# Two expert-routed feed-forward layers around a gated linear attention

A Trainium2 kernel in raw Bass, and a series of changes to it. Each change is traced through the code, then its result is given.

Tokens are normalised, ranked by expert, scattered into sorted rows in DRAM and run through a routed feed-forward layer, then a gated linear attention, then a second routed layer. SP issues the plain loads, Pool computes starting values for the inverse roots and issues the indirect scatters, ACT does the activations and copies, PE the transposes and split fp16 products, and DVE the statistics, routing arithmetic and residual adds. The feed-forward loops run over 23 row tiles with rings for rows, weight blocks and outputs, and the attention loop runs ten turns over eight batches. Everything is written per engine with explicit semaphores: each DMA adds 16, each compute signal normally adds 1, and many dependent DVE instructions wait on `dve_step`.

## The inputs

The reference program's inputs, by name, type and shape:

~~~text
L0_attn_x: float32 [8, 256, 128]
L0_attn_Wq: float32 [128, 128]
L0_attn_bq: float32 [128]
L0_attn_Wk: float32 [128, 128]
L0_attn_bk: float32 [128]
L0_attn_Wv: float32 [128, 128]
L0_attn_bv: float32 [128]
L0_attn_Wg: float32 [128, 128]
L0_attn_bg: float32 [128]
L0_attn_Wo: float32 [128, 128]
L0_attn_bo: float32 [128]
L0_ffn_wr: float32 [128]
L0_ffn_br: float32 []
L0_ffn_W1: float32 [8, 128, 512]
L0_ffn_b1: float32 [8, 512]
L0_ffn_W2: float32 [8, 512, 128]
L0_ffn_b2: float32 [8, 128]
~~~

## The kernel

This version passes the check below. Parts that the changes do not touch are left out, as marked.

~~~python
from contextlib import ExitStack
import numpy as np
import concourse.bass as bass
from concourse import mybir
FP32, FP16, BF16 = mybir.dt.float32, mybir.dt.float16, mybir.dt.bfloat16
I32, U32 = mybir.dt.int32, mybir.dt.uint32
ALU = mybir.AluOpType
ACT = mybir.ActivationFunctionType
AX = mybir.AxisListType
P = 128
B, S, D = 8, 256, 128
E, F = 8, 512
TOKENS = B * S
TT = TOKENS // P
FC = F // P
NX = TT - 1
NT = E + NX
HT = TT // 2
PARTS = ((0, 0, TT), (1, 0, HT), (1, HT, TT))
PER_BATCH = S // P
HEAD = 8
EPS = 1e-5
GROUPS = 4
GT = TT // GROUPS
ID, ROW, WIDE = D, D + 4, D + 4 + D
WIDTH = (ROW, WIDE)
NSCALE = 4096.0
WTOP = 2.0 ** 14
HSCALE = 2.0 ** -19
HUNIT = HSCALE * NSCALE
HALF = F // 2
W1H, W1L, W2H, W2L = (k * F for k in range(4))
B1, B2, BLOCK = 4 * HALF, 4 * HALF + FC, 4 * HALF + FC + D
STAGED = 2 * E * F // BLOCK
SPARED = 7 * TT * D // 2 // BLOCK
RING = STAGED + SPARED
XIN = 15
FIRST_ROWS = 10
YB = 10
AHEAD = 2
def build(nc, x_d, wq_d, bq_d, wk_d, bk_d, wv_d, bv_d, wg_d, bg_d, wo_d, bo_d,
          wr_d, br_d, w1_d, b1_d, w2_d, b2_d, out_d, sorted_d, y_d):
    ctx = ExitStack()
    with ctx:
        def sb(name, shape, dt=FP32):
            return ctx.enter_context(nc.sbuf_tensor(name, shape, dt))
        def ps(name, shape, dt=FP32):
            return ctx.enter_context(nc.psum_tensor(name, shape, dt))
        def sem(name):
            return ctx.enter_context(nc.semaphore(name))
        def fp16_view(t, n):
            return t[:].rearrange("p n w -> p (n w)").bitcast(FP16).rearrange("p (n w) -> p n w", n=n)
# ... lines 53 to 123 left out
        q_ps, g_ps = bank[1][:, 0:S], bank[7][:, 0:S]
        kv_ps = bank[2][:].rearrange("p (t a n) -> p t a n", t=PER_BATCH, a=2)
        kvh_ps = bank[3][:, 0:P]
        at_ps = bank[4][:, 0:S]
        o_ps = bank[5][:, 0:S].rearrange("p (t n) -> p t n", t=PER_BATCH)
        x_in = [sem(f"x_in{i}") for i in range(GROUPS)]
        y_in = [sem(f"y_in{i}") for i in range(GROUPS)]
        route_in, b1_in, b2_in, w_in, wa_in = sem("route_in"), sem("b1_in"), sem("b2_in"), [[sem(f"w{i}_in{k}") for k in range(E // 2)] for i in (1, 2)], sem("wa_in")
        empty_set, filled = sem("empty_set"), [sem(f"filled{f}") for f in range(2)]
        consts_done, dve_step, pool_step = sem("consts_done"), sem("dve_step"), sem("pool_step")
        b1_turned, summed, wmax_ready, wmax_turned = sem("b1_turned"), sem("summed"), sem("wmax_ready"), sem("wmax_turned")
        wdiag_ready, wmax_spread, scales = sem("wdiag_ready"), sem("wmax_spread"), sem("scales")
        bias_ready, w_high, w_low, wa_ready = sem("bias_ready"), sem("w_high"), sem("w_low"), sem("wa_ready")
        var_ready, pow_ready, rstd_ready = sem("var_ready"), sem("pow_ready"), sem("rstd_ready")
        row_high, row_low = sem("row_high"), [sem(f"row_low{p}") for p in range(len(PARTS))]
        dispatched = [sem(f"dispatched{p}") for p in range(len(PARTS))]
        onehot_ready, ranked, routed = sem("onehot_ready"), sem("ranked"), sem("routed")
        L = [{n: sem(f"f{f}_{n}") for n in ("xt_done", "xt_copied", "h_done", "relu_done", "y_added",
                                            "hh_done", "hl_done", "y_done", "y_evac")}
             for f in range(2)]
        xin_ready = [sem(f"xin_ready{u}") for u in range(XIN)]
        block_ready = [sem(f"block_ready{u}") for u in range(RING)]
        stored = [sem(f"stored{u}") for u in range(YB)]
        x1_ready, x1bo_ready, normed = sem("x1_ready"), sem("x1bo_ready"), sem("normed")
        n2_high, n2_low, nt_done, nt_copied = sem("n2_high"), sem("n2_low"), sem("nt_done"), sem("nt_copied")
        q_done, g_done, kv_done = sem("q_done"), sem("g_done"), sem("kv_done")
        qe_ready, qm_ready, q_ready, g_ready = sem("qe_ready"), sem("qm_ready"), sem("q_ready"), sem("g_ready")
        kv1_ready, ke_ready, k_ready = sem("kv1_ready"), sem("ke_ready"), sem("k_ready")
        kvh_done, kvm_ready, at_done, gated_ready = sem("kvh_done"), sem("kvm_ready"), sem("at_done"), sem("gated_ready")
        o_done, x2_ready = sem("o_done"), sem("x2_ready")
        block = ctx.enter_context(nc.Block())
        x_v = x_d.rearrange("b (h p) d -> p (b h) d", p=P)
        out_v = out_d.rearrange("b (h p) d -> p (b h) d", p=P)
        group = lambda i: slice(GT * i, GT * i + GT)
        NORM1 = [(0, 2), (2, 2), (4, 4), (8, 4), (12, 4)]
        ROOTS = [(0, 0, TT)] + [(1, t, m) for t, m in NORM1] \
            + [(2, 0, HT), (2, HT, HT - PER_BATCH), (2, TT - PER_BATCH, PER_BATCH)]
        FIRST1, FIRST2 = 1, 1 + len(NORM1)
        norm1_of = lambda t: next(g for g, (t0, m) in enumerate(NORM1) if t0 <= t < t0 + m)
        TURNS = B + 2
        HALF_TURN = B // 2 + 2
        def tile_weights(t):
            if t < E:
# ... lines 167 to 169 left out
        def moved(f, k, total, places):
            return 16 * (f * len(range(k % places, total, places)) + k // places + 1)
        @block.sync
        def _(sp):
            for i in range(GROUPS):
                sp.dma_start(xres[:, group(i), :], x_v[:, group(i), :]).then_inc(x_in[i], 16)
                if i == 0:
                    sp.dma_start(wrb[:], wr_d.rearrange("(a n) -> a n", a=1).to_broadcast([P, D])).then_inc(route_in, 16)
                    sp.dma_start(brb[:], br_d.to_broadcast([P, 1])).then_inc(route_in, 16)
            sp.wait_ge(empty_set, 1)
            fill = lambda f: sp.dma_start(sorted_d[f].rearrange("(p k) w -> p k w", p=P),
                                          empty_row[:, 0:WIDTH[f]].rearrange("p (a w) -> p a w", a=1).to_broadcast(
                                              [P, NT, WIDTH[f]])
                                          ).then_inc(filled[f], 16)
            fill(0)
            sp.dma_start(b1raw[:], b1_d.rearrange("e (c p) -> (e c) p", p=P)).then_inc(b1_in, 16)
            for e in range(0, E, 2):
                sp.dma_start(w1[:, e:e + 2, :], w1_d[e:e + 2].rearrange("e p f -> p e f")).then_inc(w_in[0][e // 2], 16)
            for e in range(0, E, 2):
                sp.dma_start(w2[:, e:e + 2, :].rearrange("p e (c d) -> p e c d", c=FC),
                             w2_d[e:e + 2].rearrange("e (c p) d -> p e c d", p=P)).then_inc(w_in[1][e // 2], 16)
            for i, w in enumerate((wq_d, wg_d, wk_d, wv_d)):
                sp.dma_start(wa[:, i, :], w).then_inc(wa_in, 16)
            sp.dma_start(b2raw[:].rearrange("p e d -> p (e d)"),
                         b2_d.rearrange("(a e) d -> a (e d)", a=1).to_broadcast([P, E * D])).then_inc(b2_in, 16)
            sp.dma_start(wo[:], wo_d).then_inc(wa_in, 16)
            for i, b in enumerate((bq_d, bg_d)):
                sp.dma_start(bqg[:, i:i + 1], b.rearrange("(n a) -> n a", a=1)).then_inc(wa_in, 16)
            for i, b in enumerate((bk_d, bv_d)):
                sp.dma_start(bkv[:, i, :], b.rearrange("(a n) -> a n", a=1).to_broadcast([P, D])).then_inc(wa_in, 16)
            sp.dma_start(bob[:], bo_d.rearrange("(a n) -> a n", a=1).to_broadcast([P, D])).then_inc(wa_in, 16)
            def ffn_loads(f):
                s = L[f]
                def weights(x):
                    if x >= RING:
                        sp.wait_ge(s["y_evac"], E + x - RING + 1)
                    e = sp.value_load(te[0:1, f, x:x + 1], min_val=0, max_val=E - 1)
                    sp.dma_start(ring[x % RING], blocks[:, bass.ds(e, 1), :].rearrange("p a w -> p (a w)")
                                 ).then_inc(block_ready[x % RING], 16)
                def rows_in(t):
                    if t >= XIN:
                        sp.wait_ge(s["xt_done"], t - XIN + 1)
                        sp.wait_ge(stored[(t - XIN) % YB], moved(f, t - XIN, NT, YB))
                    sp.dma_start(xin[:, t % XIN, 0:WIDTH[f]], sorted_d[f][t * P:(t + 1) * P, :]).then_inc(xin_ready[t % XIN], 16)
                sp.wait_ge(routed, (1, 4)[f])
                early = 3 if f else 0
                for x in range(early):
                    weights(x)
                for p, (g, t0, t1) in enumerate(PARTS):
                    if g == f:
                        sp.wait_ge(dispatched[p], 16 * (t1 - t0))
                for t in range(FIRST_ROWS):
                    rows_in(t)
                if f == 0:
                    sp.wait_ge(w_low, E)
                t = FIRST_ROWS
                for x in range(early, NX):
                    weights(x)
                    if t < NT:
                        rows_in(t)
                        t += 1
                for t in range(t, NT):
                    rows_in(t)
                for t in range(NT - YB, NT):
                    sp.wait_ge(stored[t % YB], moved(f, t, NT, YB))
            ffn_loads(0)
            for i in range(GROUPS):
                sp.dma_start(yin[:, group(i), :], y_d.rearrange("(t p) d -> p t d", p=P)[:, group(i), :]
                             ).then_inc(y_in[i], 16)
            fill(1)
            ffn_loads(1)
        @block.gpsimd
        def _(pool):
            n = [0]
            G = nc.gpsimd
            def step(ins):
                n[0] += 1
                ins.then_inc(pool_step, 1)
                pool.wait_ge(pool_step, n[0])
# ... lines 249 to 274 left out
            def root(k):
                ln, t, m = ROOTS[k]
                pool.wait_ge(var_ready, k + 1)
                G.tensor_tensor(rs0[ln][:, t:t + m], var[ln][:, t:t + m], minus_half[:, t:t + m], ALU.pow
                                ).then_inc(pow_ready, 1)
            def row_lows(b):
                pool.wait_ge(row_high, B + b + 1)
                v = slice(PER_BATCH * b, PER_BATCH * (b + 1))
                G.tensor_tensor(rows16[:, v, D:2 * D], norm[:, v, :], rows16[:, v, 0:D],
                                ALU.subtract).then_inc(row_low[1], 1)
            def dispatch(p):
# ... lines 286 to 288 left out
                for j in range(t0, t1):
                    pool.wait_ge(row_low[p], (j - t0) // PER_BATCH + 1)
                    G.indirect_dma_start(
                        sorted_d[f], bass.IndirectOffsetOnAxis(ap=pos[:, j:j + 1].bitcast(U32), axis=0),
                        rows[:, j, 0:WIDTH[f]], None).then_inc(dispatched[p], 16)
            def collect(f, t):
                s, u = L[f], t % YB
                pool.wait_ge(s[("y_evac", "y_added")[f]], t + 1)
                G.indirect_dma_start(
                    (y_d, out_d.rearrange("b s d -> (b s) d"))[f],
                    bass.IndirectOffsetOnAxis(ap=xin[:, t % XIN, ID:ID + 1].bitcast(U32), axis=0),
                    ybuf[:, u, :], None, bounds_check=TOKENS - 1, oob_is_err=False).then_inc(stored[u], 16)
            def attention_lows(b):
                pool.wait_ge(n2_high, b + 1)
# ... lines 303 to 315 left out
            for i in range(TURNS):
                if i == HALF_TURN:
                    root(FIRST2)
                if i < B:
                    k = i % 2
                    pool.wait_ge(qe_ready, i + 1)
                    G.tensor_scalar(qm[:, k], qe[:, k], 1.0, None, ALU.min).then_inc(qm_ready, 1)
                    pool.wait_ge(qm_ready, i + 1)
                    if i >= 2:
# ... lines 325 to 346 left out
        def _(act):
            A = nc.scalar
            def normalise(ln, b, done):
                for j in range(PER_BATCH * b, PER_BATCH * (b + 1)):
                    ins = A.activation(norm[:, j, :], xres[:, j, :], ACT.Identity, bias=shift[ln][:, j:j + 1],
                                       scale=rstd[ln][:, j:j + 1])
                ins.then_inc(normed, 1)
                act.wait_ge(normed, done)
            def row_highs(f, b):
                normalise(2 * f, b, (2 * B if f else 0) + b + 1)
                v = slice(PER_BATCH * b, PER_BATCH * (b + 1))
                A.activation(rows16[:, v, 0:D], norm[:, v, :], ACT.Copy).then_inc(row_high, 1)
            def weight_sum(i, k):
                act.wait_ge(w_in[i][k], 16)
                n = 2 * F
                A.activation(h32[:].rearrange("p t c n -> p (t c n)")[:, 0:n],
                             (w1, w2)[i][:, 2 * k:2 * k + 2, :].rearrange("p e f -> p (e f)"), ACT.Abs,
                             accum_out=wsum[:, i, k:k + 1]).then_inc(summed, 1)
                act.wait_ge(summed, E // 2 * i + k + 1)
            def weight_highs(e):
                A.activation(blocks16[:, e:e + 2, W1H:W1H + F], w1[:, e:e + 2, :], ACT.Copy, scale=sup[:, 0:1])
                A.activation(blocks16[:, e:e + 2, W2H:W2H + F], w2[:, e:e + 2, :], ACT.Copy, scale=sup[:, 1:2]
                             ).then_inc(w_high, 2)
            weight_sum(0, 0)
            weight_sum(0, 1)
            act.wait_ge(rstd_ready, 1)
            for k, (i, c) in enumerate(((0, 2), (0, 3), (1, 0))):
                row_highs(0, k)
                weight_sum(i, c)
            for b in range(3, B):
                row_highs(0, b)
            act.wait_ge(scales, 1)
            for e in range(0, E, 2):
                weight_highs(e)
            def ffn(f):
                s = L[f]
                def copy_turned(t):
                    act.wait_ge(s["xt_done"], t + 1)
                    if t >= 3:
                        act.wait_ge(s["h_done"], t - 2)
                    A.activation(xt[:, t % 3], xt_ps[t % 2], ACT.Copy).then_inc(s["xt_copied"], 1)
                def hidden(t):
                    act.wait_ge(s["h_done"], t + 1)
                    if t >= 3:
                        act.wait_ge(s["hl_done"], t - 2)
                    _, w = tile_weights(t)
                    for c in range(FC):
                        ins = A.activation(h32[:, t % 3, c, :], h_ps[t % 3][:, c, :], ACT.Relu,
                                           bias=w[:, B1 + c:B1 + c + 1], scale=HSCALE)
                    ins.then_inc(s["relu_done"], 1)
                if f == 0:
                    act.wait_ge(bias_ready, 1)
                copy_turned(0)
                for t in range(AHEAD):
                    copy_turned(t + 1)
                    hidden(t)
                if f == 0:
                    A.activation(wah[:], wa[:], ACT.Copy, scale=sup[:, 2:3]).then_inc(w_high, 1)
                for t in range(NT):
                    if t + AHEAD + 1 < NT:
                        copy_turned(t + AHEAD + 1)
                    if t + AHEAD < NT:
                        hidden(t + AHEAD)
            def attention_highs(b):
                act.wait_ge(rstd_ready, FIRST1 + 1 + norm1_of(PER_BATCH * b))
                normalise(1, b, B + b + 1)
                if b >= 2:
                    act.wait_ge(nt_done, b - 1)
                A.activation(nh2[:, b % 2], norm[:, PER_BATCH * b:PER_BATCH * (b + 1), :], ACT.Copy
                             ).then_inc(n2_high, 1)
            def copy_batch(b):
                act.wait_ge(nt_done, b + 1)
                if b >= 2:
                    act.wait_ge(kv_done, b - 1)
                    act.wait_ge(g_done, b - 1)
                A.activation(nt_sb[:, b % 2], nt_ps, ACT.Copy).then_inc(nt_copied, 1)
            ffn(0)
            attention_highs(0)
            copy_batch(0)
            attention_highs(1)
            for i in range(TURNS):
                k = i % 2
                if i < B:
                    act.wait_ge(q_done, i + 1)
                    if i >= 2:
                        act.wait_ge(q_ready, i - 1)
                    A.activation(qe[:, k], q_ps, ACT.Exp, bias=bqg[:, 0:1], scale=ca[:, 0:1])
                    A.activation(qr[:, k], q_ps, ACT.Relu, bias=bqg[:, 0:1], scale=ca[:, 0:1]).then_inc(qe_ready, 1)
                if i + 1 < B:
                    copy_batch(i + 1)
                if i < B:
                    act.wait_ge(g_done, i + 1)
                    if i >= 2:
                        act.wait_ge(gated_ready, i - 1)
                    A.activation(gt[:, k], g_ps, ACT.Tanh, bias=bqg[:, 1:2], scale=cg[:, 0:1]).then_inc(g_ready, 1)
                    act.wait_ge(kv1_ready, i + 1)
                    if i >= 2:
                        act.wait_ge(k_ready, i - 1)
                    A.activation(ke[:, k], kv1[:, k, :, 0, :], ACT.Exp, bias=minus_one[:, 0:1]).then_inc(ke_ready, 1)
                if i + 2 < B:
                    attention_highs(i + 2)
                if i == HALF_TURN + 1:
                    act.wait_ge(rstd_ready, FIRST2 + 1)
                    row_highs(1, 0)
                if i == HALF_TURN + 2:
                    for b in range(1, B // 2):
                        row_highs(1, b)
            for b in range(B // 2, B):
                act.wait_ge(rstd_ready, FIRST2 + 2 + (b == B - 1))
                row_highs(1, b)
            ffn(1)
        @block.tensor
        def _(pe):
            MM, T = nc.tensor.matmul, nc.tensor.transpose
            def split_matmul(out, whi, wlo, xhi, xlo):
# ... lines 462 to 469 left out
            def ffn(f):
                s = L[f]
                def turn(t):
                    pe.wait_ge(xin_ready[t % XIN], moved(f, t, NT, XIN))
                    if t >= 2:
                        pe.wait_ge(s["xt_copied"], t - 1)
                    for a in range(2):
                        ins = T(xt_ps[t % 2][:, a, :], xin16[:, t % XIN, a * D:(a + 1) * D], ident16[:])
                    ins.then_inc(s["xt_done"], 1)
                def first(t):
                    w, _ = tile_weights(t)
                    pe.wait_ge(s["xt_copied"], t + 1)
                    if t >= 3:
                        pe.wait_ge(s["relu_done"], t - 2)
                    if t < E:
                        if f == 0:
                            pe.wait_ge(w_low, t + 1)
                    else:
                        x = t - E
                        pe.wait_ge(block_ready[x % RING], moved(f, x, NX, RING))
                    for c in range(FC):
                        hi, lo = (w[:, o + c * P:o + (c + 1) * P] for o in (W1H, W1L))
                        ins = split_matmul(h_ps[t % 3][:, c, :], hi, lo, xt[:, t % 3, 0, :], xt[:, t % 3, 1, :])
                    ins.then_inc(s["h_done"], 1)
                def second(t):
                    w, _ = tile_weights(t)
                    pe.wait_ge(s["hl_done"], t + 1)
                    if t >= 2:
                        pe.wait_ge(s["y_evac"], t - 1)
                    out = y_ps[t % 2]
                    for c in range(FC):
                        hi, lo = (w[:, o + c * D:o + (c + 1) * D] for o in (W2H, W2L))
                        MM(out, hh[:, t % 3, c, :], hi, start=(c == 0), stop=False)
                        MM(out, hh[:, t % 3, c, :], lo, start=False, stop=False)
                        ins = MM(out, hl[:, t % 3, c, :], hi, start=False, stop=(c == FC - 1))
                    ins.then_inc(s["y_done"], 1)
                turn(0)
                for t in range(AHEAD):
                    turn(t + 1)
                    first(t)
                for t in range(NT):
                    if t + AHEAD + 1 < NT:
                        turn(t + AHEAD + 1)
                    if t + AHEAD < NT:
                        first(t + AHEAD)
                    second(t)
# ... lines 516 to 533 left out
            def project(b):
                k = b % 2
                pe.wait_ge(nt_copied, b + 1)
                if b >= 1:
                    pe.wait_ge(qe_ready, b)
                split_matmul(q_ps, wah[:, 0, :], wal[:, 0, :], nt_sb[:, k, 0, :], nt_sb[:, k, 1, :]).then_inc(q_done, 1)
                if b >= 1:
                    pe.wait_ge(kv1_ready, b)
# ... lines 542 to 549 left out
                if b >= 1:
                    pe.wait_ge(g_ready, b)
                split_matmul(g_ps, wah[:, 1, :], wal[:, 1, :], nt_sb[:, k, 0, :], nt_sb[:, k, 1, :]).then_inc(g_done, 1)
            def keys_values(b):
                k = b % 2
# ... lines 555 to 593 left out
        def _(dve):
            n = [0]
            V = nc.vector
            def step(ins):
                n[0] += 1
                ins.then_inc(dve_step, 1)
                dve.wait_ge(dve_step, n[0])
            def signal(ins):
                n[0] += 1
                ins.then_inc(dve_step, 1)
                return n[0]
            def tile_stats(ln, t, m):
                for j in range(t, t + m):
                    ins = V.bn_stats(stats[ln][:, j, :], xres[:, j, :])
                return ins
            def tile_dots(t, m):
                for j in range(t, t + m):
                    ins = V.tensor_tensor_reduce(out=norm[:, j, :], in0=xres[:, j, :], in1=wrb[:], scale=1.0,
                                                 scalar=0.0, op0=ALU.mult, op1=ALU.add, accum_out=dots[:, j:j + 1])
                return ins
            def variance(ln, t, m):
                for j in range(t, t + m):
                    ins = V.bn_aggr(mv[ln][:, j, :], stats[ln][:, j, :])
                step(ins)
                V.tensor_scalar(var[ln][:, t:t + m], mv[ln][:, t:t + m, 1], EPS, None, ALU.add).then_inc(var_ready, 1)
                V.tensor_scalar(varh[ln][:, t:t + m], mv[ln][:, t:t + m, 1], EPS, -0.5 * NSCALE, ALU.add, ALU.mult)
            def inverse_root_levels(k):
                ln, t, m = ROOTS[k]
                v = slice(t, t + m)
                dve.wait_ge(pow_ready, k + 1)
                n = signal(V.tensor_tensor(rsq[ln][:, v], rs0[ln][:, v], rs0[ln][:, v], ALU.mult))
                yield
                dve.wait_ge(dve_step, n)
                n = signal(V.tensor_tensor(varh[ln][:, v], rsq[ln][:, v], varh[ln][:, v], ALU.mult))
                yield
                dve.wait_ge(dve_step, n)
                n = signal(V.scalar_tensor_tensor(rstd[ln][:, v], varh[ln][:, v], 1.5 * NSCALE, rs0[ln][:, v], ALU.add, ALU.mult))
                yield
                dve.wait_ge(dve_step, n)
                V.scalar_tensor_tensor(shift[ln][:, v], mv[ln][:, v, 0], -1.0, rstd[ln][:, v], ALU.mult, ALU.mult
                                       ).then_inc(rstd_ready, 1)
                yield
            def inverse_root(k):
                for _ in inverse_root_levels(k):
                    pass
            absmax = lambda out, a: V.tensor_reduce(out, a, AX.X, ALU.max, apply_absolute_value=True)
            def row_lows(f, b):
                dve.wait_ge(row_high, B * f + b + 1)
                v = slice(PER_BATCH * b, PER_BATCH * (b + 1))
                V.tensor_tensor(rows16[:, v, D:2 * D], norm[:, v, :], rows16[:, v, 0:D], ALU.subtract
                                ).then_inc(row_low[2 * f], 1)
# ... lines 645 to 649 left out
            def raw_key(p):
                f, t0, t1 = PARTS[p]
                v = slice(t0, t1)
                return V.scalar_tensor_tensor(key[:, v], mv[2 * f][:, v, 0], wrsum[:, 0:1], dots[:, v], ALU.mult, ALU.subtract)
            def route_experts(p):
                f, t0, t1 = PARTS[p]
                v, m = slice(t0, t1), t1 - t0
                n = signal(V.tensor_tensor(rgt[:, v], key[:, v], rstd[2 * f][:, v], ALU.mult))
                yield
                dve.wait_ge(dve_step, n)
                V.tensor_scalar(rki[:, v], rgt[:, v], -1.0 / NSCALE, brb[:, 0:1], ALU.mult, ALU.add)
                n = signal(V.tensor_scalar(rk[:, v], rgt[:, v], -1.0 / NSCALE, brb[:, 0:1], ALU.mult, ALU.add))
                yield
                dve.wait_ge(dve_step, n)
                n = signal(V.tensor_tensor(rgt[:, v], rki[:, v], rk[:, v], ALU.is_gt))
                yield
                dve.wait_ge(dve_step, n)
                n = signal(V.tensor_tensor(rfl[:, v], rki[:, v], rgt[:, v], ALU.subtract))
                yield
                dve.wait_ge(dve_step, n)
                n = signal(V.tensor_scalar(rex[:, v], rfl[:, v], E - 1, None, ALU.bitwise_and))
                yield
                dve.wait_ge(dve_step, n)
                V.tensor_tensor(by_expert(onehot, p), rex[:, v].rearrange("p (a t) -> p a t", a=1).to_broadcast([P, E, m]),
                                expert_no[:, :, 0:m], ALU.is_equal).then_inc(onehot_ready, 1)
                yield
# ... lines 676 to 730 left out
            def route_second(p):
                f, t0, t1 = PARTS[p]
                n, m = E * (t1 - t0), t1 - t0
                column = lambda a: a.rearrange("p (e o) -> p e o", o=1)
                dve.wait_ge(ranked, p + 1)
                V.tensor_tensor_scan(scan[:, 0:n], ones32[:, 0:n], r_ps[:, 1, 0:n], 0.0, ALU.mult, ALU.add)
                V.tensor_copy(tot[:, 0:n], r_ps[:, 1, 0:n])
                step(V.tensor_reduce(cnt2[:], by_expert(r_ps[:, 1], p), AX.X, ALU.add))
                V.tensor_tensor(rank_base0[:], cnt[:], by_expert(tot, p)[:, :, 0], ALU.add)
                V.tensor_tensor(slot1[:, 0:n], scan[:, 0:n], tot[:, 0:n], ALU.subtract)
                step(V.tensor_tensor(cnt3[:], cnt2[:], cnt[:], ALU.add))
                V.tensor_tensor(rank_base[:], by_expert(scan, p)[:, :, 0], rank_base0[:], ALU.subtract)
                V.tensor_tensor(rank[:, 0:n], slot1[:, 0:n], r_ps[:, 0, 0:n], ALU.add)
                step(V.tensor_scalar(cnti[:], cnt3[:], float(P), -1.0, ALU.max, ALU.add))
                V.tensor_tensor(by_expert(rank, p), by_expert(rank, p), spread(rank_base[:], p), ALU.subtract)
                step(V.tensor_scalar(extra2[:], cnti[:], 7, None, ALU.logical_shift_right))
                V.scalar_tensor_tensor(by_expert(beyond, p), by_expert(rank, p), float(P), spread(adj[:], p), ALU.is_ge, ALU.mult)
                step(V.tensor_tensor_scan(extra_end2[:], ones32[:, 0:E], extra2[:], 0.0, ALU.mult, ALU.add))
                V.tensor_tensor(by_expert(newer0, p), by_expert(rank, p), spread(newer_from[:], p), ALU.is_ge)
                step(V.tensor_tensor(adj2a[:], extra_end2[:], extra2[:], ALU.subtract))
                V.tensor_tensor(by_expert(slot0, p), by_expert(rank, p), first_slot[:, :, 0:m], ALU.add)
                step(V.scalar_tensor_tensor(adj2[:], adj2a[:], float(P), adj20[:], ALU.mult, ALU.add))
                V.tensor_tensor(slot1[:, 0:n], slot0[:, 0:n], beyond[:, 0:n], ALU.add)
                step(V.tensor_tensor(by_expert(newer, p), by_expert(newer0, p), spread(adj2[:], p), ALU.mult))
                step(V.tensor_tensor(slot2[:, 0:n], slot1[:, 0:n], newer[:, 0:n], ALU.add))
                V.tensor_tensor(added_end[:], extra_end2[:], end0[:], ALU.add)
                step(V.tensor_tensor(slot3[:, 0:n], slot2[:, 0:n], onehot[:, 0:n], ALU.mult))
                step(V.tensor_reduce(posf[:, 0:m], by_expert(slot3, p).rearrange("p e t -> p t e"), AX.X, ALU.add))
                V.tensor_copy(pos[:, t0:t1], posf[:, 0:m]).then_inc(routed, 1)
                for b in range(B // 2, B):
                    row_lows(1, b)
                step(V.tensor_tensor(past[:], extra_no[:], added_end[:].rearrange("p (a e) -> p a e", a=1).to_broadcast([P, NX, E]),
                                     ALU.is_ge))
                step(V.tensor_reduce(tef[:], past[:], AX.X, ALU.add))
                step(V.tensor_tensor(tef2[:], tef[:], te0[:], ALU.add))
                V.tensor_scalar(te[:, f], tef2[:], float(E - 1), None, ALU.min).then_inc(routed, 1)
            def route(levels):
                for _ in levels:
                    pass
            def first_half_routing():
                yield from inverse_root_levels(FIRST2)
                dve.wait_ge(rstd_ready, FIRST2 + 1)
                yield from route_experts(1)
                yield from route_first(1)
            def weight_lows(e):
                dve.wait_ge(w_high, e + 2)
                for w, hi, lo, g in ((w1, W1H, W1L, 0), (w2, W2H, W2L, 1)):
                    ins = V.scalar_tensor_tensor(blocks16[:, e:e + 2, lo:lo + F], w[:, e:e + 2, :], sup[:, g:g + 1],
                                                 blocks16[:, e:e + 2, hi:hi + F], ALU.mult, ALU.subtract)
                ins.then_inc(w_low, 2)
            def attention_weights():
                dve.wait_ge(w_high, E + 1)
                V.scalar_tensor_tensor(wal[:], wa[:], sup[:, 2:3], wah[:], ALU.mult, ALU.subtract)
                V.tensor_scalar(ca[:], sexp[:, 2:3], 1.0 / (NSCALE * WTOP), None, ALU.mult)
                V.tensor_scalar(cg[:], sexp[:, 2:3], 0.5 / (NSCALE * WTOP), None, ALU.mult)
                V.tensor_scalar(wo[:], wo[:], 0.5, None, ALU.mult)
                V.tensor_scalar(bqg[:, 1:2], bqg[:, 1:2], 0.5, None, ALU.mult)
                V.memset(minus_one[:], -1.0)
                V.tensor_scalar(bkv[:, 0, :], bkv[:, 0, :], 1.0, None, ALU.add).then_inc(wa_ready, 1)
            def attention_input(g):
                t, m = NORM1[g]
                dve.wait_ge(y_in[t // GT], 16)
                V.tensor_tensor(xres[:, t:t + m, :], xres[:, t:t + m, :], yin[:, t:t + m, :], ALU.add
                                ).then_inc(x1_ready, 1)
                dve.wait_ge(x1_ready, g + 1)
                step(tile_stats(1, t, m))
                variance(1, t, m)
            def ffn(f):
                s = L[f]
                def hidden_high(t):
                    k = t % 3
                    dve.wait_ge(s["relu_done"], t + 1)
                    if t >= 3:
                        dve.wait_ge(s["y_done"], t - 2)
                    V.tensor_copy(hh[:, k], h32[:, k]).then_inc(s["hh_done"], 1)
                def split_hidden(t):
                    hidden_high(t)
                    hidden_low(t)
                def hidden_low(t):
                    k = t % 3
                    dve.wait_ge(s["hh_done"], t + 1)
                    V.tensor_tensor(hl[:, k], h32[:, k], hh[:, k], ALU.subtract).then_inc(s["hl_done"], 1)
                def output(t):
                    u = t % YB
                    dve.wait_ge(s["y_done"], t + 1)
                    if t >= YB:
                        dve.wait_ge(stored[u], moved(f, t - YB, NT, YB))
                    _, w = tile_weights(t)
                    V.scalar_tensor_tensor(ybuf[:, u, :], y_ps[t % 2], cy[:, 0:1], w[:, B2:B2 + D],
                                           ALU.mult, ALU.add).then_inc(s["y_evac"], 1)
                def add_x2(t):
                    dve.wait_ge(s["y_evac"], t + 1)
                    dve.wait_ge(xin_ready[t % XIN], moved(f, t, NT, XIN))
                    V.tensor_tensor(ybuf[:, t % YB, :], ybuf[:, t % YB, :], xin[:, t % XIN, ROW:WIDE], ALU.add
                                    ).then_inc(s["y_added"], 1)
                for t in range(AHEAD):
                    split_hidden(t)
                for t in range(NT):
                    if t >= 1:
                        output(t - 1)
                    if t + AHEAD < NT:
                        hidden_high(t + AHEAD)
                    if f == 1 and t >= 1:
                        add_x2(t - 1)
                    if t + AHEAD < NT:
                        hidden_low(t + AHEAD)
                    if f == 0:
                        if t == E:
                            attention_weights()
                output(NT - 1)
                if f == 1:
                    add_x2(NT - 1)
            for i in range(GROUPS):
                dve.wait_ge(x_in[i], 16)
                ins = tile_stats(0, GT * i, GT)
            step(ins)
            variance(0, 0, TT)
            dve.wait_ge(route_in, 32)
            V.tensor_reduce(wrsum[:], wrb[:], AX.X, ALU.add)
            step(tile_dots(0, TT))
            raw_key(0)
            inverse_root(0)
            dve.wait_ge(rstd_ready, 1)
            dve.wait_ge(consts_done, 1)
            route(route_experts(0))
# ... lines 856 to 869 left out
            step(V.tensor_reduce(wmaxt[:], wmax_ps, AX.X, ALU.max))
            V.tensor_scalar(wdiag[:], ident32[0:4, 0:4], wmaxt[:, 0:1], None, ALU.mult).then_inc(wdiag_ready, 1)
            dve.wait_ge(wmax_spread, 1)
            step(V.tensor_scalar(gmax[:], gmax_ps, 1e-30, None, ALU.max))
            step(V.tensor_scalar(sexp[:].bitcast(I32), gmax[:].bitcast(I32), 0x7F800000, None, ALU.bitwise_and))
            step(V.tensor_scalar(sinv[:].bitcast(I32), sexp[:].bitcast(I32), -1.0, float(254 << 23), ALU.mult, ALU.add))
            V.tensor_scalar(sup[:], sinv[:], WTOP, None, ALU.mult).then_inc(scales, 1)
            row_lows(0, B - 2)
            row_lows(0, B - 1)
            step(V.tensor_scalar(s1h[:], sinv[:, 0:1], WTOP * HUNIT, None, ALU.mult))
            V.tensor_scalar(blocks[:, :, B1:B1 + FC], b1_ps.rearrange("p (e c) -> p e c", e=E), s1h[:, 0:1], None, ALU.mult)
            V.tensor_scalar(cy[:], sexp[:, 0:1], sexp[:, 1:2], None, ALU.mult)
            dve.wait_ge(b2_in, 16)
            step(V.tensor_scalar(blocks[:, :, B2:B2 + D], b2raw[:], 0.5, None, ALU.mult))
            V.tensor_scalar(cy[:], cy[:], 0.5 / (HUNIT * WTOP * WTOP), None, ALU.mult).then_inc(bias_ready, 1)
            for e in range(0, E, 2):
                weight_lows(e)
            ffn(0)
            bkv2 = bkv[:].rearrange("p a n -> p (a n)")
            dve.wait_ge(wa_ready, 1)
            attention_input(0)
            attention_input(1)
            inverse_root(FIRST1)
            attention_input(2)
            inverse_root(FIRST1 + 1)
            SIDE = {0: inverse_root_levels(FIRST1 + 2), 1: inverse_root_levels(FIRST1 + 3),
                    3: inverse_root_levels(FIRST1 + 4)}
            side = iter(())
            for i in range(TURNS):
                b, c, d = i - 1, i - 2, i - 3
                if i == 0:
                    next(SIDE[0], None)
                if 0 <= d < B:
                    dve.wait_ge(x2_ready, d + 1)
                    tile_stats(2, PER_BATCH * d, PER_BATCH)
                    ins = tile_dots(PER_BATCH * d, PER_BATCH)
                    if i == HALF_TURN:
                        step(ins)
                        variance(2, 0, HT)
                        raw_key(1)
                    if i == TURNS - 1:
                        step(ins)
                        variance(2, HT, HT - PER_BATCH)
                if i < B:
                    k = i % 2
                    dve.wait_ge(kv_done, i + 1)
                    if i >= 2:
                        dve.wait_ge(kvh_done, i - 1)
                    for j in range(PER_BATCH):
                        ins = V.scalar_tensor_tensor(kv1[:, k, j].rearrange("p a n -> p (a n)"),
                                                     kv_ps[:, j].rearrange("p a n -> p (a n)"), ca[:, 0:1], bkv2,
                                                     ALU.mult, ALU.add)
                    ins.then_inc(kv1_ready, 1)
                side = SIDE.get(i, side)
                next(side, None)
                if 0 <= b < B:
                    k = b % 2
                    dve.wait_ge(kvh_done, b + 1)
                    if b >= 2:
                        dve.wait_ge(at_done, b - 1)
                    V.tensor_tensor(kvm[:, k], kvh_ps, headmask[:], ALU.mult).then_inc(kvm_ready, 1)
                next(side, None)
                if 0 <= c < B:
                    v = slice(PER_BATCH * c, PER_BATCH * (c + 1))
                    dve.wait_ge(o_done, c + 1)
                    dve.wait_ge(x1bo_ready, c + 1)
                    V.tensor_tensor(xres[:, v, :], o_ps, x1bo[:, v, :], ALU.add).then_inc(x2_ready, 1)
                if i == HALF_TURN:
                    side = first_half_routing()
                next(side, None)
                if i < B:
                    k = i % 2
                    dve.wait_ge(ke_ready, i + 1)
                    V.scalar_tensor_tensor(kk[:, k], ke[:, k], 1.0, kv1[:, k, :, 0, :], ALU.min, ALU.max
                                           ).then_inc(k_ready, 1)
                next(side, None)
                if 0 <= b < B:
                    k = b % 2
                    dve.wait_ge(at_done, b + 1)
                    dve.wait_ge(g_ready, b + 1)
                    if b >= 2:
                        dve.wait_ge(o_done, b - 1)
                    V.scalar_tensor_tensor(gat[:, k], gt[:, k], 1.0, at_ps, ALU.add, ALU.mult).then_inc(gated_ready, 1)
                if i in (0, 2):
                    attention_input(3 + i // 2)
                next(side, None)
            dve.wait_ge(x2_ready, B)
            tile_stats(2, TT - PER_BATCH, PER_BATCH)
            step(tile_dots(TT - PER_BATCH, PER_BATCH))
            variance(2, TT - PER_BATCH, PER_BATCH)
            route(side)
            raw_key(2)
            inverse_root(FIRST2 + 1)
            inverse_root(FIRST2 + 2)
            dve.wait_ge(rstd_ready, FIRST2 + 3)
            route(route_experts(2))
            route_second(2)
            ffn(1)
    return nc
_INS = ["L0_attn_x", "L0_attn_Wq", "L0_attn_bq", "L0_attn_Wk", "L0_attn_bk", "L0_attn_Wv", "L0_attn_bv",
        "L0_attn_Wg", "L0_attn_bg", "L0_attn_Wo", "L0_attn_bo", "L0_ffn_wr", "L0_ffn_br", "L0_ffn_W1",
        "L0_ffn_b1", "L0_ffn_W2", "L0_ffn_b2"]
def kernel(**inputs):
    import concourse.bacc as bacc
    from concourse.bass_utils import run_bass_kernel_spmd
    nc = bacc.Bacc("TRN2", target_bir_lowering=False, num_devices=1)
    arrays, args = {}, []
    for name in _INS:
# ... lines 978 to 981 left out
        args.append(nc.dram_tensor(f"in_{name}", a.shape, mybir.dt.from_np(a.dtype), kind="ExternalInput").ap())
    out = nc.dram_tensor("out", (B, S, D), FP32, kind="ExternalOutput").ap()
    sorted_rows = [nc.dram_tensor(f"sorted{f}", (NT * P, WIDTH[f]), FP32, kind="Internal").ap() for f in range(2)]
    y = nc.dram_tensor("y", (TOKENS, D), FP32, kind="Internal").ap()
# ... lines 986 to 989 left out
~~~

## The check

Each version is built for the chip and then run in the instruction-level simulator with its race detector on. The run must end, and the outputs must be finite and agree with the reference within bounds. A version can fail by a data race (a PSUM bank conflict among them), a semaphore race, a deadlock, NaN or inf, wrong values, a read of memory that it has not written, or a refusal by the build. The simulator fills memory that was never written with NaN and refuses most reads of bytes that still belong to an earlier tile.

## Change 1, to the kernel above

~~~diff
--- before.py
+++ after.py
@@ -127,7 +127,7 @@
         at_ps = bank[4][:, 0:S]
         o_ps = bank[5][:, 0:S].rearrange("p (t n) -> p t n", t=PER_BATCH)
         x_in = [sem(f"x_in{i}") for i in range(GROUPS)]
-        y_in = [sem(f"y_in{i}") for i in range(GROUPS)]
+        y_in = [sem(f"y_in{i}") for i in range(5)]
         route_in, b1_in, b2_in, w_in, wa_in = sem("route_in"), sem("b1_in"), sem("b2_in"), [[sem(f"w{i}_in{k}") for k in range(E // 2)] for i in (1, 2)], sem("wa_in")
         empty_set, filled = sem("empty_set"), [sem(f"filled{f}") for f in range(2)]
         consts_done, dve_step, pool_step = sem("consts_done"), sem("dve_step"), sem("pool_step")
@@ -212,7 +212,7 @@
                         sp.wait_ge(stored[(t - XIN) % YB], moved(f, t - XIN, NT, YB))
                     sp.dma_start(xin[:, t % XIN, 0:WIDTH[f]], sorted_d[f][t * P:(t + 1) * P, :]).then_inc(xin_ready[t % XIN], 16)
                 sp.wait_ge(routed, (1, 4)[f])
-                early = 3 if f else 0
+                early = 2 if f else 0
                 for x in range(early):
                     weights(x)
                 for p, (g, t0, t1) in enumerate(PARTS):
@@ -233,8 +233,8 @@
                 for t in range(NT - YB, NT):
                     sp.wait_ge(stored[t % YB], moved(f, t, NT, YB))
             ffn_loads(0)
-            for i in range(GROUPS):
-                sp.dma_start(yin[:, group(i), :], y_d.rearrange("(t p) d -> p t d", p=P)[:, group(i), :]
+            for i, (t, m) in enumerate(NORM1):
+                sp.dma_start(yin[:, t:t + m, :], y_d.rearrange("(t p) d -> p t d", p=P)[:, t:t + m, :]
                              ).then_inc(y_in[i], 16)
             fill(1)
             ffn_loads(1)
@@ -378,6 +378,7 @@
             act.wait_ge(scales, 1)
             for e in range(0, E, 2):
                 weight_highs(e)
+            A.activation(wah[:], wa[:], ACT.Copy, scale=sup[:, 2:3]).then_inc(w_high, 1)
             def ffn(f):
                 s = L[f]
                 def copy_turned(t):
@@ -400,8 +401,6 @@
                 for t in range(AHEAD):
                     copy_turned(t + 1)
                     hidden(t)
-                if f == 0:
-                    A.activation(wah[:], wa[:], ACT.Copy, scale=sup[:, 2:3]).then_inc(w_high, 1)
                 for t in range(NT):
                     if t + AHEAD + 1 < NT:
                         copy_turned(t + AHEAD + 1)
@@ -432,13 +431,14 @@
                         act.wait_ge(q_ready, i - 1)
                     A.activation(qe[:, k], q_ps, ACT.Exp, bias=bqg[:, 0:1], scale=ca[:, 0:1])
                     A.activation(qr[:, k], q_ps, ACT.Relu, bias=bqg[:, 0:1], scale=ca[:, 0:1]).then_inc(qe_ready, 1)
-                if i + 1 < B:
-                    copy_batch(i + 1)
                 if i < B:
                     act.wait_ge(g_done, i + 1)
                     if i >= 2:
                         act.wait_ge(gated_ready, i - 1)
                     A.activation(gt[:, k], g_ps, ACT.Tanh, bias=bqg[:, 1:2], scale=cg[:, 0:1]).then_inc(g_ready, 1)
+                if i + 1 < B:
+                    copy_batch(i + 1)
+                if i < B:
                     act.wait_ge(kv1_ready, i + 1)
                     if i >= 2:
                         act.wait_ge(k_ready, i - 1)
@@ -834,9 +834,6 @@
                         add_x2(t - 1)
                     if t + AHEAD < NT:
                         hidden_low(t + AHEAD)
-                    if f == 0:
-                        if t == E:
-                            attention_weights()
                 output(NT - 1)
                 if f == 1:
                     add_x2(NT - 1)
@@ -884,6 +881,7 @@
             V.tensor_scalar(cy[:], cy[:], 0.5 / (HUNIT * WTOP * WTOP), None, ALU.mult).then_inc(bias_ready, 1)
             for e in range(0, E, 2):
                 weight_lows(e)
+            attention_weights()
             ffn(0)
             bkv2 = bkv[:].rearrange("p a n -> p (a n)")
             dve.wait_ge(wa_ready, 1)
@@ -937,12 +935,16 @@
                 if i == HALF_TURN:
                     side = first_half_routing()
                 next(side, None)
+                if i == HALF_TURN + 2:
+                    next(side, None)
                 if i < B:
                     k = i % 2
                     dve.wait_ge(ke_ready, i + 1)
                     V.scalar_tensor_tensor(kk[:, k], ke[:, k], 1.0, kv1[:, k, :, 0, :], ALU.min, ALU.max
                                            ).then_inc(k_ready, 1)
                 next(side, None)
+                if i == HALF_TURN + 2:
+                    next(side, None)
                 if 0 <= b < B:
                     k = b % 2
                     dve.wait_ge(at_done, b + 1)
@@ -959,7 +961,6 @@
             variance(2, TT - PER_BATCH, PER_BATCH)
             route(side)
             raw_key(2)
-            inverse_root(FIRST2 + 1)
             inverse_root(FIRST2 + 2)
             dve.wait_ge(rstd_ready, FIRST2 + 3)
             route(route_experts(2))
~~~

The change loads `yin` in the five NORM1 pieces with a `y_in` semaphore each, moves the `wah` copy and `attention_weights` before `ffn`, reorders `copy_batch`, adds `next(side, None)` calls and drops `inverse_root(FIRST2 + 1)`. Two things are to be checked: whether the `y_in` count awaited in `attention_input` covers every `yin` tile added, and whether `rstd_ready` reaches every count awaited on it.

NORM1 is [(0, 2), (2, 2), (4, 4), (8, 4), (12, 4)], and SP now issues one DMA per piece, each adding 16 to its own `y_in[i]`. `attention_input(g)` still holds `dve.wait_ge(y_in[t // GT], 16)` with GT = 4. For g = 0 that is `y_in[0]`, the load of tiles 0 and 1. For g = 1, t = 2 and 2 // 4 = 0, so DVE waits on `y_in[0]` again, while tiles 2 and 3 arrive under `y_in[1]`. The Trainium skill's DMA page states that only the full 16 means that all of a DMA's data has landed, and `y_in[0]` counts only the earlier load of tiles 0 and 1. The `tensor_tensor` of `attention_input(1)` therefore reads `yin[:, 2:4, :]` with nothing ordering it behind that load: a data race.

Each run of `inverse_root_levels` adds one to `rstd_ready`: k = 0, five layer-1 pieces, `FIRST2` and `FIRST2 + 2`, eight in all. `dve.wait_ge(rstd_ready, FIRST2 + 3)` asks for 9, a second fault that would park DVE. It is met later, since that wait follows the turns and `attention_input(1)` precedes them.

Verdict: it fails with a data race.

Result: the version failed with a data race.

~~~text
RaceCondition: Single-core race (core 0)
READ(yin) without proper synchronization with prior op WRITE(yin) that updates y_in1 to 16, but this READ only waited on y_in1 >= 0. The prior op is SDMA packets on HWDGE queue of SP (qSPDynamicHW) engines 0,1,2,3,4,5,6,7,8,9,10,11,12,13,14,15 (#66 on engine 0).
Prior Instruction I-375 :  SP DMACopy out=[dt.float32@yin_set+256:[[2048, 128], [128, 2], [1, 128]]] in=[dt.float32@y_set+32768:[[128, 128], [16384, 2], [1, 128]]] queue=qSPDynamicHW mode=Copy oob_is_err=True cce_op=AluOpType.bypass single_packet=False ant_dge_precooked=True  update:S[y_in1]+=16
[cut]
~~~

## Change 2, to the kernel above

~~~diff
--- before.py
+++ after.py
@@ -127,7 +127,7 @@
         at_ps = bank[4][:, 0:S]
         o_ps = bank[5][:, 0:S].rearrange("p (t n) -> p t n", t=PER_BATCH)
         x_in = [sem(f"x_in{i}") for i in range(GROUPS)]
-        y_in = [sem(f"y_in{i}") for i in range(GROUPS)]
+        y_in = [sem(f"y_in{i}") for i in range(5)]
         route_in, b1_in, b2_in, w_in, wa_in = sem("route_in"), sem("b1_in"), sem("b2_in"), [[sem(f"w{i}_in{k}") for k in range(E // 2)] for i in (1, 2)], sem("wa_in")
         empty_set, filled = sem("empty_set"), [sem(f"filled{f}") for f in range(2)]
         consts_done, dve_step, pool_step = sem("consts_done"), sem("dve_step"), sem("pool_step")
@@ -157,7 +157,7 @@
         group = lambda i: slice(GT * i, GT * i + GT)
         NORM1 = [(0, 2), (2, 2), (4, 4), (8, 4), (12, 4)]
         ROOTS = [(0, 0, TT)] + [(1, t, m) for t, m in NORM1] \
-            + [(2, 0, HT), (2, HT, HT - PER_BATCH), (2, TT - PER_BATCH, PER_BATCH)]
+            + [(2, 0, HT), (2, HT, HT // 2), (2, HT + HT // 2, HT // 2)]
         FIRST1, FIRST2 = 1, 1 + len(NORM1)
         norm1_of = lambda t: next(g for g, (t0, m) in enumerate(NORM1) if t0 <= t < t0 + m)
         TURNS = B + 2
~~~

The change declares five `y_in` semaphores and splits the second half of the layer-2 tiles in ROOTS into two pieces of `HT // 2` tiles. Two things are to be checked: whether the `var` columns read by each `root` call are written by the `var_ready` count it awaits, and whether the `rstd_ready` count awaited before each `row_highs(1, b)` covers the `rstd` and `shift` columns it reads.

FIRST2 is 6. `variance(2, HT, HT - PER_BATCH)` writes `var` columns 8 to 13 and gives the eighth `var_ready`; `variance(2, TT - PER_BATCH, PER_BATCH)` writes 14 and 15 and gives the ninth. `root(7)` waits for 8 and now reads columns 8 to 11; `root(8)` waits for 9 and reads 12 to 15. Both ranges are written by those counts. The fifth `y_in` is never touched: loads use indices 0 to 3, and `y_in[t // GT]` reaches 12 // 4 = 3.

`inverse_root(FIRST2 + 1)` now covers columns 8 to 11 and raises `rstd_ready` to 8. `inverse_root(FIRST2 + 2)` covers 12 to 15, waits for `pow_ready` 9 first, and raises it to 9 with its write of `shift`. ACT still waits for `FIRST2 + 2 + (b == B - 1)`, which is 8 for b = 4, 5 and 6. `row_highs(1, 6)` normalises j = 12 and 13, reading `shift[2]` and `rstd[2]` in those columns at count 8. Their writes belong to count 9, so ACT's read of `shift` column 12 races with DVE.

Verdict: it fails with a data race.

Result: the version failed with a data race.

~~~text
RaceCondition: Single-core race (core 0)
READ(shift2) without proper synchronization with prior op WRITE(shift2) which is DVE instruction #439, but this READ is only synchronized with DVE instructions through #435.
Prior Instruction I-4291 : DVE TensorScalarPtr wait:S[dve_step]>=87 out=[dt.float32@shift2_set+12:[[16, 128], [1, 4]]] in=[dt.float32@mv2_set+24:[[32, 128], [2, 4]], -1, dt.float32@rstd2_set+12:[[16, 128], [1, 4]]] op0=AluOpType.mult reverse0=False op1=AluOpType.mult reverse1=False apply_transpose=False is_tensor_scalar_addr=False is_scalar_tensor_tensor=True is_tensor_tensor_scan=False negate_second_output=False  update:S[rstd_ready]++1
[cut]
~~~

## Change 3, to the kernel above

This one passes the check and is taken as given; a later change starts from it.

~~~diff
--- before.py
+++ after.py
@@ -127,7 +127,7 @@
         at_ps = bank[4][:, 0:S]
         o_ps = bank[5][:, 0:S].rearrange("p (t n) -> p t n", t=PER_BATCH)
         x_in = [sem(f"x_in{i}") for i in range(GROUPS)]
-        y_in = [sem(f"y_in{i}") for i in range(GROUPS)]
+        y_in = [sem(f"y_in{i}") for i in range(5)]
         route_in, b1_in, b2_in, w_in, wa_in = sem("route_in"), sem("b1_in"), sem("b2_in"), [[sem(f"w{i}_in{k}") for k in range(E // 2)] for i in (1, 2)], sem("wa_in")
         empty_set, filled = sem("empty_set"), [sem(f"filled{f}") for f in range(2)]
         consts_done, dve_step, pool_step = sem("consts_done"), sem("dve_step"), sem("pool_step")
@@ -212,7 +212,7 @@
                         sp.wait_ge(stored[(t - XIN) % YB], moved(f, t - XIN, NT, YB))
                     sp.dma_start(xin[:, t % XIN, 0:WIDTH[f]], sorted_d[f][t * P:(t + 1) * P, :]).then_inc(xin_ready[t % XIN], 16)
                 sp.wait_ge(routed, (1, 4)[f])
-                early = 3 if f else 0
+                early = 2 if f else 0
                 for x in range(early):
                     weights(x)
                 for p, (g, t0, t1) in enumerate(PARTS):
@@ -233,8 +233,8 @@
                 for t in range(NT - YB, NT):
                     sp.wait_ge(stored[t % YB], moved(f, t, NT, YB))
             ffn_loads(0)
-            for i in range(GROUPS):
-                sp.dma_start(yin[:, group(i), :], y_d.rearrange("(t p) d -> p t d", p=P)[:, group(i), :]
+            for i, (t, m) in enumerate(NORM1):
+                sp.dma_start(yin[:, t:t + m, :], y_d.rearrange("(t p) d -> p t d", p=P)[:, t:t + m, :]
                              ).then_inc(y_in[i], 16)
             fill(1)
             ffn_loads(1)
@@ -378,6 +378,7 @@
             act.wait_ge(scales, 1)
             for e in range(0, E, 2):
                 weight_highs(e)
+            A.activation(wah[:], wa[:], ACT.Copy, scale=sup[:, 2:3]).then_inc(w_high, 1)
             def ffn(f):
                 s = L[f]
                 def copy_turned(t):
@@ -400,8 +401,6 @@
                 for t in range(AHEAD):
                     copy_turned(t + 1)
                     hidden(t)
-                if f == 0:
-                    A.activation(wah[:], wa[:], ACT.Copy, scale=sup[:, 2:3]).then_inc(w_high, 1)
                 for t in range(NT):
                     if t + AHEAD + 1 < NT:
                         copy_turned(t + AHEAD + 1)
@@ -432,13 +431,14 @@
                         act.wait_ge(q_ready, i - 1)
                     A.activation(qe[:, k], q_ps, ACT.Exp, bias=bqg[:, 0:1], scale=ca[:, 0:1])
                     A.activation(qr[:, k], q_ps, ACT.Relu, bias=bqg[:, 0:1], scale=ca[:, 0:1]).then_inc(qe_ready, 1)
-                if i + 1 < B:
-                    copy_batch(i + 1)
                 if i < B:
                     act.wait_ge(g_done, i + 1)
                     if i >= 2:
                         act.wait_ge(gated_ready, i - 1)
                     A.activation(gt[:, k], g_ps, ACT.Tanh, bias=bqg[:, 1:2], scale=cg[:, 0:1]).then_inc(g_ready, 1)
+                if i + 1 < B:
+                    copy_batch(i + 1)
+                if i < B:
                     act.wait_ge(kv1_ready, i + 1)
                     if i >= 2:
                         act.wait_ge(k_ready, i - 1)
@@ -772,6 +772,7 @@
                 dve.wait_ge(rstd_ready, FIRST2 + 1)
                 yield from route_experts(1)
                 yield from route_first(1)
+                yield from inverse_root_levels(FIRST2 + 1)
             def weight_lows(e):
                 dve.wait_ge(w_high, e + 2)
                 for w, hi, lo, g in ((w1, W1H, W1L, 0), (w2, W2H, W2L, 1)):
@@ -789,7 +790,7 @@
                 V.tensor_scalar(bkv[:, 0, :], bkv[:, 0, :], 1.0, None, ALU.add).then_inc(wa_ready, 1)
             def attention_input(g):
                 t, m = NORM1[g]
-                dve.wait_ge(y_in[t // GT], 16)
+                dve.wait_ge(y_in[g], 16)
                 V.tensor_tensor(xres[:, t:t + m, :], xres[:, t:t + m, :], yin[:, t:t + m, :], ALU.add
                                 ).then_inc(x1_ready, 1)
                 dve.wait_ge(x1_ready, g + 1)
@@ -834,9 +835,6 @@
                         add_x2(t - 1)
                     if t + AHEAD < NT:
                         hidden_low(t + AHEAD)
-                    if f == 0:
-                        if t == E:
-                            attention_weights()
                 output(NT - 1)
                 if f == 1:
                     add_x2(NT - 1)
@@ -884,6 +882,7 @@
             V.tensor_scalar(cy[:], cy[:], 0.5 / (HUNIT * WTOP * WTOP), None, ALU.mult).then_inc(bias_ready, 1)
             for e in range(0, E, 2):
                 weight_lows(e)
+            attention_weights()
             ffn(0)
             bkv2 = bkv[:].rearrange("p a n -> p (a n)")
             dve.wait_ge(wa_ready, 1)
@@ -937,12 +936,16 @@
                 if i == HALF_TURN:
                     side = first_half_routing()
                 next(side, None)
+                if i == HALF_TURN + 2:
+                    next(side, None)
                 if i < B:
                     k = i % 2
                     dve.wait_ge(ke_ready, i + 1)
                     V.scalar_tensor_tensor(kk[:, k], ke[:, k], 1.0, kv1[:, k, :, 0, :], ALU.min, ALU.max
                                            ).then_inc(k_ready, 1)
                 next(side, None)
+                if i == HALF_TURN + 2:
+                    next(side, None)
                 if 0 <= b < B:
                     k = b % 2
                     dve.wait_ge(at_done, b + 1)
@@ -959,7 +962,6 @@
             variance(2, TT - PER_BATCH, PER_BATCH)
             route(side)
             raw_key(2)
-            inverse_root(FIRST2 + 1)
             inverse_root(FIRST2 + 2)
             dve.wait_ge(rstd_ready, FIRST2 + 3)
             route(route_experts(2))
~~~

## Change 4, on top of change 3

This one passes the check and is taken as given; later changes start from it.

~~~diff
--- before.py
+++ after.py
@@ -157,7 +157,7 @@
         group = lambda i: slice(GT * i, GT * i + GT)
         NORM1 = [(0, 2), (2, 2), (4, 4), (8, 4), (12, 4)]
         ROOTS = [(0, 0, TT)] + [(1, t, m) for t, m in NORM1] \
-            + [(2, 0, HT), (2, HT, HT - PER_BATCH), (2, TT - PER_BATCH, PER_BATCH)]
+            + [(2, 0, HT), (2, HT, HT // 2), (2, HT + HT // 2, HT // 2)]
         FIRST1, FIRST2 = 1, 1 + len(NORM1)
         norm1_of = lambda t: next(g for g, (t0, m) in enumerate(NORM1) if t0 <= t < t0 + m)
         TURNS = B + 2
@@ -452,7 +452,7 @@
                     for b in range(1, B // 2):
                         row_highs(1, b)
             for b in range(B // 2, B):
-                act.wait_ge(rstd_ready, FIRST2 + 2 + (b == B - 1))
+                act.wait_ge(rstd_ready, FIRST2 + 2)
                 row_highs(1, b)
             ffn(1)
         @block.tensor
@@ -617,10 +617,10 @@
                 step(ins)
                 V.tensor_scalar(var[ln][:, t:t + m], mv[ln][:, t:t + m, 1], EPS, None, ALU.add).then_inc(var_ready, 1)
                 V.tensor_scalar(varh[ln][:, t:t + m], mv[ln][:, t:t + m, 1], EPS, -0.5 * NSCALE, ALU.add, ALU.mult)
-            def inverse_root_levels(k):
-                ln, t, m = ROOTS[k]
-                v = slice(t, t + m)
-                dve.wait_ge(pow_ready, k + 1)
+            def inverse_root_levels(k, pieces=1):
+                ln, t, _ = ROOTS[k]
+                v = slice(t, t + sum(m for _, _, m in ROOTS[k:k + pieces]))
+                dve.wait_ge(pow_ready, k + pieces)
                 n = signal(V.tensor_tensor(rsq[ln][:, v], rs0[ln][:, v], rs0[ln][:, v], ALU.mult))
                 yield
                 dve.wait_ge(dve_step, n)
@@ -633,8 +633,8 @@
                 V.scalar_tensor_tensor(shift[ln][:, v], mv[ln][:, v, 0], -1.0, rstd[ln][:, v], ALU.mult, ALU.mult
                                        ).then_inc(rstd_ready, 1)
                 yield
-            def inverse_root(k):
-                for _ in inverse_root_levels(k):
+            def inverse_root(k, pieces=1):
+                for _ in inverse_root_levels(k, pieces):
                     pass
             absmax = lambda out, a: V.tensor_reduce(out, a, AX.X, ALU.max, apply_absolute_value=True)
             def row_lows(f, b):
@@ -772,7 +772,6 @@
                 dve.wait_ge(rstd_ready, FIRST2 + 1)
                 yield from route_experts(1)
                 yield from route_first(1)
-                yield from inverse_root_levels(FIRST2 + 1)
             def weight_lows(e):
                 dve.wait_ge(w_high, e + 2)
                 for w, hi, lo, g in ((w1, W1H, W1L, 0), (w2, W2H, W2L, 1)):
@@ -900,15 +899,14 @@
                     next(SIDE[0], None)
                 if 0 <= d < B:
                     dve.wait_ge(x2_ready, d + 1)
-                    tile_stats(2, PER_BATCH * d, PER_BATCH)
-                    ins = tile_dots(PER_BATCH * d, PER_BATCH)
+                    ins = tile_stats(2, PER_BATCH * d, PER_BATCH)
+                    if i < TURNS - 1:
+                        ins = tile_dots(PER_BATCH * d, PER_BATCH)
+                    if i in (HALF_TURN, HALF_TURN + 2):
+                        step(ins)
                     if i == HALF_TURN:
-                        step(ins)
                         variance(2, 0, HT)
                         raw_key(1)
-                    if i == TURNS - 1:
-                        step(ins)
-                        variance(2, HT, HT - PER_BATCH)
                 if i < B:
                     k = i % 2
                     dve.wait_ge(kv_done, i + 1)
@@ -920,14 +918,16 @@
                                                      ALU.mult, ALU.add)
                     ins.then_inc(kv1_ready, 1)
                 side = SIDE.get(i, side)
-                next(side, None)
+                if i < TURNS - 1:
+                    next(side, None)
                 if 0 <= b < B:
                     k = b % 2
                     dve.wait_ge(kvh_done, b + 1)
                     if b >= 2:
                         dve.wait_ge(at_done, b - 1)
                     V.tensor_tensor(kvm[:, k], kvh_ps, headmask[:], ALU.mult).then_inc(kvm_ready, 1)
-                next(side, None)
+                if i < TURNS - 1:
+                    next(side, None)
                 if 0 <= c < B:
                     v = slice(PER_BATCH * c, PER_BATCH * (c + 1))
                     dve.wait_ge(o_done, c + 1)
@@ -936,16 +936,12 @@
                 if i == HALF_TURN:
                     side = first_half_routing()
                 next(side, None)
-                if i == HALF_TURN + 2:
-                    next(side, None)
                 if i < B:
                     k = i % 2
                     dve.wait_ge(ke_ready, i + 1)
                     V.scalar_tensor_tensor(kk[:, k], ke[:, k], 1.0, kv1[:, k, :, 0, :], ALU.min, ALU.max
                                            ).then_inc(k_ready, 1)
                 next(side, None)
-                if i == HALF_TURN + 2:
-                    next(side, None)
                 if 0 <= b < B:
                     k = b % 2
                     dve.wait_ge(at_done, b + 1)
@@ -953,17 +949,21 @@
                     if b >= 2:
                         dve.wait_ge(o_done, b - 1)
                     V.scalar_tensor_tensor(gat[:, k], gt[:, k], 1.0, at_ps, ALU.add, ALU.mult).then_inc(gated_ready, 1)
+                if i == HALF_TURN + 2:
+                    variance(2, HT, HT // 2)
+                    for _ in range(4):
+                        next(side, None)
                 if i in (0, 2):
                     attention_input(3 + i // 2)
                 next(side, None)
             dve.wait_ge(x2_ready, B)
-            tile_stats(2, TT - PER_BATCH, PER_BATCH)
-            step(tile_dots(TT - PER_BATCH, PER_BATCH))
-            variance(2, TT - PER_BATCH, PER_BATCH)
+            step(tile_stats(2, TT - PER_BATCH, PER_BATCH))
+            variance(2, HT + HT // 2, HT // 2)
+            tile_dots(TT - 2 * PER_BATCH, 2 * PER_BATCH)
             route(side)
             raw_key(2)
-            inverse_root(FIRST2 + 2)
-            dve.wait_ge(rstd_ready, FIRST2 + 3)
+            inverse_root(FIRST2 + 1, pieces=2)
+            dve.wait_ge(rstd_ready, FIRST2 + 2)
             route(route_experts(2))
             route_second(2)
             ffn(1)
~~~

## Change 5, on top of change 4

~~~diff
--- before.py
+++ after.py
@@ -834,6 +834,9 @@
                         add_x2(t - 1)
                     if t + AHEAD < NT:
                         hidden_low(t + AHEAD)
+                    if f == 0:
+                        if t == E:
+                            attention_weights()
                 output(NT - 1)
                 if f == 1:
                     add_x2(NT - 1)
@@ -881,7 +884,6 @@
             V.tensor_scalar(cy[:], cy[:], 0.5 / (HUNIT * WTOP * WTOP), None, ALU.mult).then_inc(bias_ready, 1)
             for e in range(0, E, 2):
                 weight_lows(e)
-            attention_weights()
             ffn(0)
             bkv2 = bkv[:].rearrange("p a n -> p (a n)")
             dve.wait_ge(wa_ready, 1)
~~~

The change moves the `attention_weights` call from just before `ffn(0)` on DVE into the loop of `ffn(0)`, after `hidden_low` at `t == E`. Two things are to be checked: whether `w_high` reaches `E + 1` without needing work that DVE issues after that wait, and whether every reader of `wal`, `ca`, `cg`, `wo`, `bqg` and `bkv` is ordered after the writes at their new place.

`attention_weights` opens with `dve.wait_ge(w_high, E + 1)`, which is 9. ACT's four `weight_highs` calls add 2 each, and the `wah` copy adds the ninth; in the version it starts from that copy stands before ACT's `ffn`. Ahead of it ACT waits only on `w_in`, its own `summed` and `normed`, `rstd_ready` 1 and `scales` 1. DVE gives the last two before `ffn(0)`, so 9 needs nothing behind the new wait.

The last write, to `bkv`, carries `wa_ready`, and the skill's PSUM page states that VectorE's queue is strict FIFO. DVE holds `dve.wait_ge(wa_ready, 1)` before `attention_input(0)`, ahead of its own reads of `ca` and `bkv`. ACT reads `ca`, `cg`, `bqg` and `minus_one` behind `attention_highs(0)`, which waits for `rstd_ready` 2, given by `inverse_root(FIRST1)` after that wait. PE's `project` reads `wal` behind `nt_copied`, which ACT signals later still. `wo` enters the product behind `o_done`, whose operand `gat` DVE writes only in the turns. Waits ahead of the old place also precede the new one, so the inputs stay covered.

Verdict: it passes the check.

Result: the version passed the check.
